# A change to a kernel

A Trainium2 kernel in raw Bass for eight cores. Each change is traced through the code before it is run; then its result is given, and at the end why.

## The inputs

From the reference program:

~~~python
kernel_name = 'mk_recurrent_d1_jaxref_1024_a8fac0'
~~~

The reference program's inputs, by name, type and shape, before any split over the cores:

~~~text
L0_attn_hidden_states: float32 [16, 2048, 1024]
L0_attn_x0_mu: float32 [1024]
L0_attn_x0_w: float32 [160, 1024]
L0_attn_x2_w: float32 [1024, 160]
L0_attn_x_bias: float32 [5, 1024]
L0_attn_r_w: float32 [512, 1024]
L0_attn_w_w1: float32 [64, 1024]
L0_attn_w_w2: float32 [512, 64]
L0_attn_w_b2: float32 [512]
L0_attn_k_w: float32 [512, 1024]
L0_attn_v_w: float32 [1024, 1024]
L0_attn_g_w: float32 [1024, 1024]
L0_attn_bonus: float32 [4, 128]
L0_attn_gn_w: float32 [1024]
L0_attn_gn_b: float32 [1024]
L0_attn_o_w: float32 [1024, 1024]
L0_ffn_w_gate: int32 [3072, 1024]
L0_ffn_w_up: int32 [3072, 1024]
L0_ffn_w_down: int32 [1024, 3072]
~~~

## The kernel

This version passes the check below. Parts that the changes do not touch are left out, as marked.

~~~python
import numpy as np
import concourse.bass as bass
import concourse.mybir as mybir
from concourse.bass_utils import run_bass_kernel_spmd
F32 = mybir.dt.float32
BF16 = mybir.dt.bfloat16
I32 = mybir.dt.int32
U8 = mybir.dt.uint8
AF = mybir.ActivationFunctionType
ALU = mybir.AluOpType
AX = mybir.AxisListType
B, L, D = 16, 2048, 1024
NCORES = 8
SPC = B // NCORES
T = 512
NMT = L // T
NST = T // 128
TH = T // 2
NC = D // 128
KD, VD, NH, DK, DV, CH = 512, 1024, 4, 128, 256, 32
GLR, LR, HHID = 64, 32, 3072
NHC = HHID // 128
EPS = 1e-5
INV127 = 1.0 / 127.0
NCH = T // CH
W33 = NCH * 33
def host_consts():
    t = np.arange(128)
    sel = np.tile((t[:, None] < t[None, :]).astype(np.uint8), (1, NH))
    ident = np.zeros((128, 64), np.int32)
    ident[t, t // 2] = np.where(t % 2, 0x3F800000, 0x3F80)
    return {"c_ident": ident, "c_sel": sel}
IR, IW, IK, IV, IG = 0, 1, 2, 3, 4
# ... lines 34 to 36 left out
    def lhsT_tiles(w):
        o, i = w.shape
        return np.ascontiguousarray(w.T.reshape(i // 128, 128, o).transpose(1, 0, 2))
    def halves(w):
        return np.stack([lhsT_tiles(w[0:512]), lhsT_tiles(w[512:1024])])
# ... lines 42 to 74 left out
WSHAPES = {
# ... lines 76 to 83 left out
    "w_gu": ([NHC, 128, 2, NC, 128], I32), "w_fd": ([2, 128, NHC, 512], I32),
    "c_ident": ([128, 64], I32), "c_sel": ([128, NH * 128], U8),
}
N_MT = SPC * NMT
LAST = N_MT - 1
NGU = 6
NWD = 5
RING = ["r", "k", "v0", "v1", "g0", "g1", "o0", "o1"]
LAST_CAST_GU = [3 if h < 6 else 2 + (h + h // 4) % 4 if h < 18 else 2 + 2 * (h % 2)
                for h in range(NHC)]
LAST_CAST_RING = [3, 3, 3, 3, 4, 4, 1, 1]
LAST_CAST = 5
XB0 = 4
MIX_POS = {IW: 0, IR: 1, IK: 2, IV: 3, IG: 4}
XIN_SLOT = {IW: 0, IR: 1, IK: 0, IV: 1, IG: 0}
def tally(uses):
    casts = plain = kept = 0
    for i, last in uses:
        if i <= last:
            casts += 1
            kept += i == last
        else:
            plain += 1
    return casts, plain, kept
def gu_chunk(it, hc):
    return hc if it % 2 == 0 else NHC - 1 - hc
def gu_loaded(it, hc):
    return it < N_MT and (it == 0 or hc >= NGU)
def gu_cast(it, hc):
    return gu_loaded(it, hc) and it <= LAST_CAST_GU[gu_chunk(it, hc)]
def gu_counts(it, hc):
    sl = gu_chunk(it, hc) % NGU
    return tally([(i, LAST_CAST_GU[gu_chunk(i, q)]) for i in range(it + 1)
                  for q in range(NHC) if (i, q) <= (it, hc)
                  and gu_chunk(i, q) % NGU == sl and gu_loaded(i, q)])
def ring_counts(it, j):
    return tally([(i, LAST_CAST_RING[h]) for i in range(it + 1)
                  for h in range(j % 4, 8, 4) if (i, h) <= (it, j)])
def wd_slot_of(half, g):
    return g if g < 3 else 3 + half
def wd_order(second):
    return (3, 0, 1, 2) if second else (0, 1, 2, 3)
def by_dma(it):
    return it >= XB0
def xn_pe(n):
    return min(n, 4 * (XB0 + 1))
def xn_dma(n):
    return n - xn_pe(n)
def og_pe(n):
    return min(n, 4 * XB0) + max(0, n - (4 * LAST + 2))
def og_dma(n):
    return n - og_pe(n)
def build_program():
    nc = bass.Bass("TRN2", target_bir_lowering=False,
                   dynamic_dma_scratch_size=4096)
    x_d = nc.dram_tensor("x", [SPC, L, D], F32, kind="ExternalInput").ap()
    out_d = nc.dram_tensor("out", [SPC, L, D], F32, kind="ExternalOutput").ap()
    wdr = {n: nc.dram_tensor(n, shp, dt, kind="ExternalInput").ap()
           for n, (shp, dt) in WSHAPES.items()}
    kept_gu = nc.dram_tensor("kept_gu", [NHC, 128, 2, NC, 128], BF16).ap()
    kept_ring = nc.dram_tensor("kept_ring", [8, 128, NC, 512], BF16).ap()
    kept_wd = nc.dram_tensor("kept_wd", [2, 3, 128, 6, 512], BF16).ap()
    ring_src = [wdr["w_r"], wdr["w_k"], wdr["w_v"][0], wdr["w_v"][1],
                wdr["w_g"][0], wdr["w_g"][1], wdr["w_o"][0], wdr["w_o"][1]]
    A = nc.alloc_sbuf_tensor
# ... lines 149 to 170 left out
    sb_k = A("sb_k", [128, NH, T], BF16)
    sb_ke = A("sb_ke", [128, NH, T], BF16)
    sb_x64 = A("sb_x64", [128, NH, T], BF16)
    sb_qt = A("sb_qt", [128, NH, T], BF16)
    sb_ks = A("sb_ks", [128, NH, T], BF16)
    sb_S = A("sb_S", [128, NH, DV], F32)
    sb_Sb = A("sb_Sb", [128, NH, DV], BF16)
# ... lines 178 to 188 left out
    sb_Gs = A("sb_Gs", [128, NH * NST, 4], F32)
    sb_G64 = A("sb_G64", [128, NH * NST, 4], F32)
# ... lines 191 to 226 left out
    PB = [nc.alloc_psum_tensor("PB%d" % i, [128, 512], F32) for i in range(8)]
    GB = [PB[0], PB[2]]
    UB = [PB[1], PB[3]]
    PM = PB[4:8]
# ... lines 231 to 237 left out
    def S(name):
        if name not in sems:
            sems[name] = nc.alloc_semaphore(name)
        return sems[name]
    (d_id, d_cst, d_x0w, d_x2w, d_w2c, d_gn) = (
        S("d_" + n) for n in ("id", "cst", "x0w", "x2w", "w2c", "gn"))
    d_x = [S("d_x0"), S("d_x1")]
    d_res = [S("d_res%d" % t) for t in range(NST)]
    d_out = [S("d_out%d" % t) for t in range(NST)]
    d_gu = [S("d_gu%d" % i) for i in range(NGU)]
    d_ring = [S("d_ring%d" % i) for i in range(4)]
# ... lines 249 to 259 left out
    (v_init, v_xnt, v_xnT, v_xin0, v_mx, v_xin, v_h, v_qk, v_dg, v_scan, v_suf,
     v_fac, v_S, v_o, v_sel, v_bn, v_og, v_sg, v_out) = (
         S("v_" + n) for n in (
             "init", "xnt", "xnT", "xin0", "mx", "xin", "h", "qk", "dg", "scan",
             "suf", "fac", "S", "o", "sel", "bn", "og", "sg", "out"))
    (t_xn, t_gu, t_x0, t_mx, t_w1, t_r, t_k, t_w2, t_dg, t_v, t_g, t_mt, t_ks,
     t_o, t_ow, t_wd, t_D, t_og, t_O) = (S("t_" + n) for n in (
         "xn", "gu", "x0", "mx", "w1", "r", "k", "w2", "dg", "v", "g", "mt",
         "ks", "o", "ow", "wd", "D", "og", "O"))
    p_ln, p_gn, p_mean, p_msq, p_var, p_ve = (
        S("p_" + n) for n in ("ln", "gn", "mean", "msq", "var", "ve"))
    d_rep = {n: S("d_rep%d" % n) for n in (IR, IK, IV, IG)}
    d_xp = [S("d_xp0"), S("d_xp1")]
    d_xt, d_og = [S("d_xt0"), S("d_xt1")], [S("d_og0"), S("d_og1")]
    d_wx = [S("d_wx0"), S("d_wx1")]
    p_init, v_lbn = S("p_init"), S("v_lbn")
    d_sel, v_ones, t_gnb, a_gnb, a_wx = (S("d_sel"), S("v_ones"), S("t_gnb"), S("a_gnb"), S("a_wx"))
    with nc.Block() as pre:
        first_x = d_x + d_xp
        all_sems = [s_ for s_ in sems.values() if s_ not in first_x + [d_id]]
        n_sp = len(all_sems) // 10
        @pre.sync
        def _(e):
            for j in range(NST):
                e.sem_clear(first_x[j])
                e.dma_start(x_first[j], x_d[0, j * 128:(j + 1) * 128, :]
                            ).then_inc(first_x[j], 16)
            for s_ in all_sems[:n_sp]:
                e.sem_clear(s_)
        @pre.gpsimd
        def _(e):
            for s_ in all_sems[n_sp::4]:
                e.sem_clear(s_)
        @pre.scalar
        def _(e):
            e.sem_clear(d_id)
            e.dma_start(sb_id[:].bitcast(I32), wdr["c_ident"]).then_inc(d_id, 16)
            for s_ in all_sems[n_sp + 1::4]:
                e.sem_clear(s_)
        @pre.vector
        def _(e):
            for s_ in all_sems[n_sp + 2::4]:
                e.sem_clear(s_)
        @pre.tensor
        def _(e):
            for s_ in all_sems[n_sp + 3::4]:
                e.sem_clear(s_)
    def tok(it, t):
        s, m = divmod(it, NMT)
        return s, slice(m * T + t * 128, m * T + (t + 1) * 128)
    def og_by_dma(it, t):
        return by_dma(it) and not (it == LAST and t >= 2)
    def ogT(it, t):
        if og_by_dma(it, t) and t % 2:
            return sb_q[:].rearrange("p h t -> p (h t)")[:, 0:1024].rearrange(
                "p (c t) -> p c t", c=NC)
        return sb_ogT[:]
    def wait_dma_pairs(e, pair, count):
        for p in range(2):
            if (count + 1 - p) // 2:
                e.wait_ge(pair[p], 16 * ((count + 1 - p) // 2))
    def wait_xn_blocks(e, n):
        wait_dma_pairs(e, d_xt, xn_dma(n))
        if not xn_dma(n):
            e.wait_ge(v_xnT, n)
    def wait_og_blocks(e, n):
        wait_dma_pairs(e, d_og, og_dma(n))
        e.wait_ge(a_ogT, og_pe(n))
    def out_banks(it, t):
        return PB[2:4] if it == LAST and t == 2 else P_o
    def d_unit(it, u):
        return u % 4, u // 4, u // 4 ^ it % 2
    def sync_program(e):
        def load_x(it, j):
            n = 4 * it + j
            s, ts = tok(it, j)
            if j < 2:
                e.wait_ge(t_v, 8 * it)
            else:
                e.wait_ge(v_xnt, n - 1)
            e.dma_start(x_ln[j % 2], x_d[s, ts, :]).then_inc(d_x[j % 2], 16)
        def load_res(it, t):
            s, ts = tok(it, t)
            if t < 2:
                e.wait_ge(t_g, 8 * (it + 1))
            else:
                e.wait_ge(t_D, 8 * it + 5)
            e.dma_start(res[t], x_d[s, ts, :]).then_inc(d_res[t], 16)
        def store_out(it, t):
            s, ts = tok(it, t)
            e.wait_ge(v_out, 4 * it + t + 1)
            if it == LAST and t == 3:
                e.dma_start(out_d[s, ts, 0:512], res[t][:, 0:512]
                            ).then_inc(d_out[t], 16)
                e.wait_ge(v_out, 4 * it + t + 2)
                e.dma_start(out_d[s, ts, 512:1024], res[t][:, 512:1024]
                            ).then_inc(d_out[t], 16)
                return
            e.dma_start(out_d[s, ts, :], res[t]).then_inc(d_out[t], 16)
        def replicate_x5(it, n):
            if n == IG:
                e.wait_ge(t_mx, 10 * it + 2 * MIX_POS[IR] + 2)
            else:
                e.wait_ge(a_x5, it + 1)
            for j in range(4):
                e.dma_start(x5_rep[n][32 * j:32 * j + 32, :], x5_src[n]
                            ).then_inc(d_rep[n], 16)
        def keep_gu(it, hc):
            h = gu_chunk(it, hc)
            if not gu_loaded(it, hc) or it != LAST_CAST_GU[h]:
                return
            e.wait_ge(d_gu[h % NGU], 16 * gu_counts(it, hc)[0])
            e.dma_start(kept_gu[h], sb_gu[:, h % NGU]
                        ).then_inc(k_gu[h % NGU], 16)
        def keep_ring(it, j):
            if it != LAST_CAST_RING[j]:
                return
            e.wait_ge(d_ring[j % 4], 32 * ring_counts(it, j)[0])
            e.dma_start(kept_ring[j], sb_ring[:, j % 4]
                        ).then_inc(k_ring[j % 4], 16)
        def keep_wd(half, g):
            if half and g < 2:
                e.wait_ge(d_wx[g], 32)
                e.dma_start(kept_wd[half, g], sb_ring[:, g, 0:6, :]
                            ).then_inc(k_wd[half][g], 16)
                return
            e.wait_ge(d_wd[g], 32 * (half + 1))
            e.dma_start(kept_wd[half, g], sb_wd[:, g]
                        ).then_inc(k_wd[half][g], 16)
        def transpose_xn(it, j):
            n = 4 * it + j
            e.wait_ge(v_xnt, n + 1)
            if j == 0:
                e.wait_ge(t_gu, NHC * it)
                e.wait_ge(v_xin, 5 * it)
            e.dma_start_transpose(sb_xnT[:, :, 128 * j:128 * j + 128],
                                  xnt[j % 2]).then_inc(d_xt[j % 2], 16)
        def transpose_og(it, t):
            if not og_by_dma(it, t):
                return
            e.wait_ge(v_og, 4 * it + t + 1)
            if t % 2:
                e.wait_ge(t_mt, 4 * it + 4)
                e.wait_ge(t_O, 4 * it + t - 1)
            else:
                e.wait_ge(t_O, 4 * it + max(t - 1, 0))
            e.dma_start_transpose(ogT(it, t), sb_gate[:, t, :]
                                  ).then_inc(d_og[t % 2], 16)
        def late_loop(it):
            nxt = it + 1 < N_MT
            if nxt:
                load_x(it + 1, 2)
                transpose_xn(it + 1, 0)
            load_res(it, 0)
            load_res(it, 1)
            if nxt:
                load_x(it + 1, 3)
                transpose_xn(it + 1, 1)
            transpose_og(it, 0)
            if nxt:
                transpose_xn(it + 1, 2)
            transpose_og(it, 1)
            if nxt:
                transpose_xn(it + 1, 3)
            load_res(it, 2)
            load_res(it, 3)
            store_out(it, 0)
            transpose_og(it, 2)
            store_out(it, 1)
            transpose_og(it, 3)
            if nxt:
                for hc in range(4):
                    keep_gu(it + 1, hc)
                keep_ring(it + 1, 0)
                keep_ring(it + 1, 1)
            store_out(it, 2)
            store_out(it, 3)
        e.dma_start(sb_sel[:], wdr["c_sel"]).then_inc(d_sel, 16)
        for it in range(N_MT):
            nxt = it + 1 < N_MT
# ... lines 440 to 447 left out
            keep_gu(it, 9)
            keep_ring(it, 2)
            for hc in range(10, 13):
                keep_gu(it, hc)
            keep_ring(it, 3)
            for hc in range(13, 17):
                keep_gu(it, hc)
            if it == 1:
                keep_wd(0, 0)
                keep_wd(0, 1)
                keep_wd(1, 2)
            keep_ring(it, 4)
            for hc in range(17, 22):
                keep_gu(it, hc)
            if nxt:
                load_x(it + 1, 0)
                load_x(it + 1, 1)
            keep_ring(it, 5)
            keep_gu(it, 22)
            keep_gu(it, 23)
# ... lines 468 to 474 left out
            if it == 0:
                keep_wd(0, 2)
            if nxt:
                load_x(it + 1, 3)
            keep_ring(it, 6)
            keep_ring(it, 7)
            if nxt:
                for hc in range(4):
# ... lines 483 to 485 left out
            if it == 0:
                keep_wd(1, 0)
                keep_wd(1, 1)
            store_out(it, 0)
# ... lines 490 to 497 left out
    def pool_program(e):
        def cast_gu(it, hc):
            if not gu_cast(it, hc):
                return
            n = it * NHC + hc
            h = gu_chunk(it, hc)
            sl = h % NGU
            if n >= NGU:
                e.wait_ge(t_gu, n - NGU + 1)
                kept = gu_counts(*divmod(n - NGU, NHC))[2]
                if kept:
                    e.wait_ge(k_gu[sl], 16 * kept)
            e.dma_start(sb_gu[:, sl], wdr["w_gu"][h],
                        max_dma_last_dim=8192).then_inc(d_gu[sl], 16)
        def cast_ring(it, j, p):
            if it > LAST_CAST_RING[j]:
                return
            sl = j % 4
            if p:
                e.dma_start(sb_ring[:, sl, 4:8], ring_src[j][:, 4:8],
                            max_dma_last_dim=8192).then_inc(d_ring[sl], 16)
                return
            if j < 2 and it == 1:
                e.wait_ge(t_D, 8)
                e.wait_ge(k_wd[1][j], 16)
            elif j < 2 and it:
                e.wait_ge(t_g, 8 * it - 4 + 4 * j)
            elif j < 4 and it:
                e.wait_ge(t_O, 4 * it)
            elif j == 4:
                e.wait_ge(t_r, it + 1)
            elif j == 5:
                e.wait_ge(t_k, it + 1)
            elif j >= 6:
                e.wait_ge(t_v, 8 * it + 4 * (j - 5))
            kept = ring_counts(it, j)[2] - (it == LAST_CAST_RING[j])
            if kept:
                e.wait_ge(k_ring[sl], 16 * kept)
            e.dma_start(sb_ring[:, sl, 0:4], ring_src[j][:, 0:4],
                        max_dma_last_dim=8192).then_inc(d_ring[sl], 16)
# ... lines 538 to 553 left out
        def ln_rstd(it, j):
# ... lines 555 to 568 left out
            e.tensor_scalar(out=lr[:, 0:1], in0=st[:, 0:1], scalar1=1.0 / D,
                            scalar2=None, op0=ALU.mult)
            e.tensor_scalar(out=lr[:, 1:2], in0=st[:, 1:2], scalar1=1.0 / D,
                            scalar2=EPS, op0=ALU.mult, op1=ALU.add
                            ).then_inc(p_mean, 1)
            e.wait_ge(p_mean, stats)
            e.tensor_tensor(out=lr[:, 2:3], in0=lr[:, 0:1], in1=lr[:, 0:1],
                            op=ALU.mult).then_inc(p_msq, 1)
            e.wait_ge(p_msq, stats)
            e.tensor_tensor(out=lr[:, 3:4], in0=lr[:, 1:2], in1=lr[:, 2:3],
# ... lines 579 to 582 left out
        def gn_rstd(it, t):
            n = 4 * it + t
            e.wait_ge(v_bn, n + 1)
            if n:
                e.wait_ge(v_og, n)
            e.tensor_scalar(out=sb_ve[:], in0=sb_mv[:, :, 1], scalar1=EPS,
                            scalar2=None, op0=ALU.add).then_inc(p_ve, 1)
            e.wait_ge(p_ve, n + 1)
            e.tensor_tensor(out=sb_rs[:], in0=sb_ve[:], in1=sb_mh[:],
                            op=ALU.pow).then_inc(p_gn, 1)
        e.memset(sb_mh[:], -0.5).then_inc(p_init, 1)
        cast_gu(0, 0)
        cast_gu(0, 1)
        ln_rstd(0, 0)
        e.dma_start(sb_wx0[:], wdr["w_x0"]).then_inc(d_x0w, 16)
        ln_rstd(0, 1)
        e.dma_start(gn_rows, wdr["w_gn"]).then_inc(d_gn, 16)
        ln_rstd(0, 2)
        cast_gu(0, 2)
        ln_rstd(0, 3)
        e.dma_start(sb_wx2[:], wdr["w_x2"]).then_inc(d_x2w, 16)
        e.dma_start(sb_ww1[:], wdr["w_w1"]).then_inc(d_x2w, 16)
        cast_gu(0, 3)
        cast_ring(0, 0, 0)
        cast_ring(0, 0, 1)
        cast_gu(0, 4)
        cast_gu(0, 5)
        e.dma_start(sb_ww2[:], wdr["w_w2"]).then_inc(d_w2c, 16)
        e.dma_start(sb_u[:], wdr["w_u"]).then_inc(d_w2c, 16)
        cast_gu(0, 6)
        cast_gu(0, 7)
        cast_gu(0, 8)
        cast_ring(0, 1, 0)
        cast_gu(0, 9)
        cast_gu(0, 10)
        cast_ring(0, 1, 1)
        cast_gu(0, 11)
        cast_gu(0, 12)
        cast_ring(0, 2, 0)
        cast_gu(0, 13)
        cast_ring(0, 2, 1)
        cast_gu(0, 14)
        cast_ring(0, 3, 0)
        cast_gu(0, 15)
        cast_ring(0, 3, 1)
        cast_gu(0, 16)
        cast_ring(0, 4, 0)
        cast_gu(0, 17)
        cast_gu(0, 18)
        cast_ring(0, 4, 1)
        cast_gu(0, 19)
        cast_wd(0, 0, 0)
        cast_gu(0, 20)
        cast_ring(0, 5, 0)
        cast_gu(0, 21)
        cast_gu(0, 22)
        cast_ring(0, 5, 1)
        cast_gu(0, 23)
        cast_wd(0, 0, 1)
        for g in range(1, 4):
            cast_wd(0, g, 0)
            cast_wd(0, g, 1)
        for it in range(N_MT):
            nxt = it + 1 < N_MT
            if it:
                for hc in range(NGU, 8):
                    if it == 1:
                        cast_ring(1, hc - NGU, 0)
                        cast_ring(1, hc - NGU, 1)
                    cast_gu(it, hc)
                for j in range(2, 6):
                    for p in range(2):
                        cast_ring(it, j, p)
                        cast_gu(it, 4 * j + 2 * p)
                        cast_gu(it, 4 * j + 2 * p + 1)
            else:
                for j in (6, 7):
# ... lines 660 to 684 left out
    def scalar_program(e):
        def load_gu(it, hc):
            if not gu_loaded(it, hc) or gu_cast(it, hc):
                return
            h = gu_chunk(it, hc)
            sl = h % NGU
            kept = gu_counts(it, hc)[2]
            if it <= LAST_CAST + 1:
                e.wait_ge(k_gu[sl], 16 * kept)
            e.dma_start(sb_gu[:, sl], kept_gu[h]).then_inc(l_gu[sl], 16)
        def load_ring(it, j):
            if it >= N_MT or it <= LAST_CAST_RING[j]:
                return
            sl = j % 4
            kept = ring_counts(it, j)[2]
            if it <= LAST_CAST + 1:
                e.wait_ge(k_ring[sl], 16 * kept)
            e.dma_start(sb_ring[:, sl], kept_ring[j]).then_inc(l_ring[sl], 16)
        def load_wd(it, g):
            if it == 0:
                return
            half = 1 - it % 2
            e.wait_ge(t_wd, 3 * it + g + 1)
            if it == 1:
                e.wait_ge(k_wd[0][g], 16)
                e.wait_ge(k_wd[1][g], 16)
            e.dma_start(sb_wd[:, g], kept_wd[half, g]).then_inc(l_wd[g], 16)
        def load_moved_wd(g):
            e.wait_ge(t_wd, g + 1)
            e.wait_ge(k_wd[0][g], 16)
            e.wait_ge(k_wd[1][g], 16)
            e.dma_start(sb_wd[:, g], kept_wd[1, g]).then_inc(l_wd[g], 16)
        def ln_stat(it, j):
            n = 4 * it + j
            src = x_ln[j % 2]
            e.wait_ge(d_x[j % 2], 16 * (n // 2))
            e.wait_ge(p_ln, n - 3)
            e.wait_ge(v_h, NHC * it)
            e.drain()
            e.activation(out=junk, in_=src, func=AF.Copy,
                         bias=0.0, scale=1.0, accum_out=sb_ls[:, j, 0:1])
            e.drain()
            e.activation(out=junk, in_=src, func=AF.Square,
                         accum_out=sb_ls[:, j, 1:2]).then_inc(a_stat, 1)
        def silu_gu(it, hc):
            p = hc % 2
            n = it * NHC + hc
            e.wait_ge(t_gu, n + 1)
            if n >= 2:
                e.wait_ge(v_h, n - 1)
            e.activation(out=sb_scr[:, p, :], in_=GB[p][:], func=AF.Silu,
                         bias=0.0, scale=INV127).then_inc(a_silu, 1)
            load_gu(*divmod(n + NGU, NHC))
        def silu_down(it, u):
            t, _, half = d_unit(it, u)
            e.wait_ge(t_D, 8 * it + u + 1)
            if u == 0 and it:
                e.wait_ge(v_sg, 4 * it)
            e.activation(out=gff[:, t * D + half * 512:t * D + half * 512 + 512],
                         in_=PB[u % 2][:], func=AF.Silu, bias=0.0, scale=INV127
                         ).then_inc(a_D, 1)
        def copy_ksT(it, t):
            e.wait_ge(t_ks, 4 * it + t + 1)
            e.activation(out=sb_ksT[:].rearrange("p h t -> p (h t)"),
                         in_=P_tr[:, 0:512], func=AF.Copy, bias=0.0, scale=1.0
                         ).then_inc(a_ksT, 1)
        def copy_ogT(it, t):
            n = 4 * it + t
            if og_by_dma(it, t):
                return
            e.wait_ge(t_og, og_pe(n + 1))
            if n:
                e.wait_ge(t_O, n)
            e.activation(out=sb_ogT[:].rearrange("p c t -> p (c t)"), in_=P_og,
                         func=AF.Copy, bias=0.0, scale=1.0).then_inc(a_ogT, 1)
# ... lines 760 to 798 left out
        def copy_gn(k):
            dst = (sb_gnw, sb_gnb)[k // 2][:]
            e.wait_ge(t_gnb, k + 1)
            e.activation(out=dst[:, 512 * (k % 2):512 * (k % 2) + 512],
                         in_=PM[k % 2][:], func=AF.Copy, bias=0.0, scale=1.0
                         ).then_inc(a_gnb, 1)
# ... lines 805 to 815 left out
        for it in range(N_MT):
# ... lines 817 to 839 left out
            if it:
                e.wait_ge(t_ow, 4 * it)
                e.wait_ge(v_fac, it)
            for j in range(4):
                e.wait_ge(t_r, it + 1)
# ... lines 845 to 878 left out
            for half in range(2):
# ... lines 880 to 885 left out
                load_ring(it + 1, half)
            for t in range(NST):
                if nxt and t < 3:
                    ln_stat(it + 1, t + 1)
# ... lines 890 to 908 left out
    def vector_program(e):
        def make_h(it, hc):
            p = hc % 2
            n = it * NHC + hc
            e.wait_ge(a_silu, n + 1)
            if hc == 0 and it:
                e.wait_ge(t_D, 8 * it)
            e.scalar_tensor_tensor(out=sb_hall[:, gu_chunk(it, hc), :], in0=UB[p][:],
                                   scalar=INV127, in1=sb_scr[:, p, :],
                                   op0=ALU.mult, op1=ALU.mult).then_inc(v_h, 1)
        def ln_xnt(it, j):
            n = 4 * it + j
            e.wait_ge(p_ln, n + 1)
            if n >= 2:
                wait_dma_pairs(e, d_xt, xn_dma(n - 1))
                if not xn_dma(n - 1):
                    e.wait_ge(t_xn, n - 1)
            e.tensor_scalar(out=xnt[j % 2],
                            in0=x_ln[j % 2] if it else x_first[j],
                            scalar1=sb_lr[:, j, 0:1], op0=ALU.subtract,
                            scalar2=sb_lr[:, j, 4:5], op1=ALU.mult
                            ).then_inc(v_xnt, 1)
        def copy_xnT(it, j):
            n = 4 * it + j
            e.wait_ge(t_xn, n + 1)
            if j == 0 and it:
                e.wait_ge(t_gu, NHC * it)
            e.tensor_copy(out=sb_xnT[:, :, j * 128:(j + 1) * 128],
                          in_=P_tr.rearrange("p (c t) -> p c t", c=NC)
                          ).then_inc(v_xnT, 1)
        def shift_and_xin0(it):
            if it and it % NMT == 0:
                e.wait_ge(t_ow, 4 * it)
                e.memset(sb_stash[:], 0.0)
                e.memset(sb_S[:].rearrange("p h v -> p (h v)"), 0.0)
                e.memset(sb_Sb[:].rearrange("p h v -> p (h v)"), 0.0)
            if it == 0:
                e.wait_ge(d_cst, 32)
                e.wait_ge(v_xnT, 4)
            elif by_dma(it - 1):
                wait_xn_blocks(e, 4 * (it + 1))
            e.drain()
            e.tensor_tensor(out=sb_dT[:, :, 0:1], in0=sb_stash[:],
                            in1=sb_xnT[:, :, 0:1], op=ALU.subtract)
            e.tensor_tensor(out=sb_dT[:, :, 1:T], in0=sb_xnT[:, :, 0:T - 1],
                            in1=sb_xnT[:, :, 1:T], op=ALU.subtract)
            e.drain()
            e.tensor_copy(out=sb_stash[:], in_=sb_xnT[:, :, T - 1:T])
            for c in range(NC):
                e.tensor_scalar(out=sb_xin[:, 1, c, :], in0=sb_dT[:, c, :],
                                scalar1=sb_x0mu[:, c:c + 1], scalar2=None,
                                op0=ALU.mult)
            e.drain()
            e.tensor_tensor(out=sb_xin[:, 1], in0=sb_xin[:, 1], in1=sb_xnT[:],
                            op=ALU.add).then_inc(v_xin0, 1)
        def mix_half(it, n, half):
            k = MIX_POS[n]
            p = XIN_SLOT[n]
            e.wait_ge(t_mx, 10 * it + 2 * k + half + 1)
            if half == 0:
                if n == IW:
                    if it:
                        e.wait_ge(t_g, 8 * it)
                        e.wait_ge(d_out[0], 16 * it)
                        e.wait_ge(d_out[1], 16 * it)
                elif n == IR:
                    e.wait_ge(t_x0, it + 1)
                elif n == IK:
                    e.wait_ge(t_w1, it + 1)
                elif n == IV:
                    e.wait_ge(t_r, it + 1)
                else:
                    e.wait_ge(t_k, it + 1)
            for j in range(4):
                c = 4 * half + j
                e.scalar_tensor_tensor(out=sb_xin[:, p, c, :], in0=PM[j][:],
                                       scalar=sb_xb[:, n, c:c + 1],
                                       in1=sb_dT[:, c, :], op0=ALU.add,
                                       op1=ALU.mult).then_inc(v_mx, 1)
        def mix_sum(it, n):
            p = XIN_SLOT[n]
            e.drain()
            e.tensor_tensor(out=sb_xin[:, p], in0=sb_xin[:, p], in1=sb_xnT[:],
                            op=ALU.add).then_inc(v_xin, 1)
        def bcast(g):
            return g.unsqueeze(2).broadcast_to([128, NH * NCH, CH])
        def chunks(x):
            return x[:].rearrange("p h (c j) -> p (h c) j", j=CH)
        def flat(x):
            return x[:].rearrange("p h t -> p (h t)")
        def qk_product(it):
            e.wait_ge(a_q, 4 * it + 4)
            e.wait_ge(a_k, 4 * it + 4)
            if it:
                e.wait_ge(t_mt, 4 * it)
            e.tensor_tensor(out=flat(sb_x64), in0=flat(sb_q), in1=flat(sb_k),
                            op=ALU.mult).then_inc(v_qk, 1)
        def clear_pads(it):
            e.wait_ge(d_rep[IG], 64 * (it + 1))
            e.memset(sb_wc[:, :, :, 0:1], 0.0)
            e.memset(smask, 1.0)
            e.drain()
            e.memset(smask.rearrange("p (c j) -> p c j", j=33)[:, :, 0:1], 0.0)
        def copy_diag(it):
            e.wait_ge(t_dg, it + 1)
            e.tensor_copy(out=sb_diag[:], in_=PM[3][:, 0:16]).then_inc(v_dg, 1)
        def factors(it):
            for h in range(NH):
                e.wait_ge(a_we, 4 * it + h + 1)
                w1d = sb_wc[:, h].rearrange("p c j -> p (c j)")
                e.tensor_tensor_scan(out=w1d, data0=smask, data1=w1d,
                                     initial=0.0, op0=ALU.mult, op1=ALU.add
                                     ).then_inc(v_scan, 1)
            e.drain()
            if it:
                e.wait_ge(t_og, og_pe(4 * it))
                wait_dma_pairs(e, d_og, og_dma(4 * it))
            for h in range(NH):
                e.tensor_tensor(out=suf[:, h], in0=sb_wc[:, h, :, 1:33],
                                in1=sb_wc[:, h, :, 32:33].broadcast_to(
                                    [128, NCH, 32]),
                                op=ALU.subtract).then_inc(v_suf, 1)
            e.wait_ge(a_exE, 4 * it + 4)
            e.tensor_tensor(out=flat(sb_q), in0=flat(sb_q), in1=flat(sb_qt),
                            op=ALU.mult)
            e.wait_ge(a_exI, 4 * it + 4)
            e.tensor_tensor(out=flat(sb_ke), in0=flat(sb_ke), in1=flat(sb_k),
                            op=ALU.mult)
            e.wait_ge(a_dd, it + 1)
            e.tensor_copy(out=sb_Gp[:, :, 1:2], in_=dd4[:, :, 0:1])
            e.tensor_copy(out=sb_Gs[:, :, 2:3], in_=dd4[:, :, 3:4])
            e.tensor_copy(out=sb_G64[:, :, 0:1], in_=dd4[:, :, 1:2])
            e.tensor_copy(out=sb_G64[:, :, 3:4], in_=dd4[:, :, 2:3])
            e.tensor_tensor(out=sb_Gp[:, :, 2:3], in0=dd4[:, :, 0:1],
                            in1=dd4[:, :, 1:2], op=ALU.mult)
            e.tensor_tensor(out=sb_Gs[:, :, 1:2], in0=dd4[:, :, 2:3],
                            in1=dd4[:, :, 3:4], op=ALU.mult)
            e.drain()
            e.tensor_tensor(out=sb_Gp[:, :, 3:4], in0=sb_Gp[:, :, 2:3],
                            in1=dd4[:, :, 2:3], op=ALU.mult)
            e.tensor_tensor(out=sb_Gs[:, :, 0:1], in0=sb_Gs[:, :, 1:2],
                            in1=dd4[:, :, 1:2], op=ALU.mult)
            e.tensor_tensor(out=sb_GS[:].unsqueeze(2), in0=sb_Gp[:, :, 2:3],
                            in1=sb_Gs[:, :, 1:2], op=ALU.mult)
            e.wait_ge(a_exS, 4 * it + 4)
            e.tensor_tensor(out=flat(sb_k), in0=flat(sb_k), in1=flat(sb_ks),
                            op=ALU.mult)
            make_h(it, 17)
            make_h(it, 18)
        def cross_factors(it):
            e.drain()
            def half_blocks(x, half):
                return x[:].rearrange("p h (b f j) -> p (h b) f j", f=2, j=64
                                      )[:, :, half, :].rearrange(
                                          "p b (c j) -> p b c j", j=CH)
            for half, src in ((0, sb_k), (1, sb_q)):
                e.tensor_tensor(out=half_blocks(sb_x64, half),
                                in0=half_blocks(src, half),
                                in1=sb_G64[:, :, 2 * half:2 * half + 2
                                           ].unsqueeze(3).broadcast_to(
                                               [128, NH * NST, 2, CH]),
                                op=ALU.mult)
            e.tensor_tensor(out=chunks(sb_qt), in0=chunks(sb_q),
                            in1=bcast(sb_Gp[:].rearrange("p b c -> p (b c)")),
                            op=ALU.mult)
            e.tensor_tensor(out=chunks(sb_ks), in0=chunks(sb_k),
                            in1=bcast(sb_Gs[:].rearrange("p b c -> p (b c)")),
                            op=ALU.mult).then_inc(v_fac, 1)
        def select_scores(it, t):
            e.wait_ge(t_mt, 4 * it + t + 1)
            if it == 0 and t == 0:
                e.wait_ge(d_sel, 16)
            e.copy_predicated(out=sb_mt[:].rearrange("p h t -> p (h t)"),
                              mask=sb_sel[:], data=P_mt[:]).then_inc(v_sel, 1)
        def update_state(it, t):
            e.wait_ge(t_ow, 4 * it + t + 1)
            for h in range(NH):
                e.scalar_tensor_tensor(
                    out=sb_S[:, h, :], in0=sb_S[:, h, :],
                    scalar=sb_GS[:, 4 * h + t:4 * h + t + 1],
                    in1=P_w[h // 2][:, 256 * (h % 2):256 * (h % 2) + 256],
                    op0=ALU.mult, op1=ALU.add)
            e.drain()
            e.tensor_copy(out=sb_Sb[:].rearrange("p h v -> p (h v)"),
                          in_=sb_S[:].rearrange("p h v -> p (h v)")
                          ).then_inc(v_S, 1)
        def evac_o(it, t):
            for h in range(NH):
                if h % 2 == 0:
                    e.wait_ge(t_o, 8 * it + 2 * t + h // 2 + 1)
                i = e.scalar_tensor_tensor(
                    out=o_sb[:, 256 * h:256 * h + 256],
                    in0=sb_v[:, t, 256 * h:256 * h + 256],
                    scalar=sb_diag[:, 4 * t + h:4 * t + h + 1],
                    in1=P_o[h // 2][:, 256 * (h % 2):256 * (h % 2) + 256],
                    op0=ALU.mult, op1=ALU.add)
                if h % 2:
                    i.then_inc(v_o, 1)
        def group_stats(it, t):
            e.drain()
            for h in range(NH):
                e.bn_stats(out=sb_bs[:, h, :], in_=o_sb[:, 256 * h:256 * h + 256])
            e.drain()
            for h in range(NH):
                i = e.bn_aggr(out=sb_mv[:, h, :], in_=sb_bs[:, h, :])
            i.then_inc(v_bn, 1)
        def group_norm(it, t):
            n = 4 * it + t
            e.wait_ge(p_gn, n + 1)
            for h in range(NH):
                e.tensor_scalar(out=z_sb[:, 256 * h:256 * h + 256],
                                in0=o_sb[:, 256 * h:256 * h + 256],
                                scalar1=sb_mv[:, h, 0:1], op0=ALU.subtract,
                                scalar2=sb_rs[:, h:h + 1], op1=ALU.mult)
            e.drain()
            if n == 0:
                e.wait_ge(a_gnb, 4)
            e.tensor_tensor(out=z_sb, in0=z_sb, in1=sb_gnw[:], op=ALU.mult)
            e.drain()
            e.tensor_tensor(out=z_sb, in0=z_sb, in1=sb_gnb[:], op=ALU.add)
            e.drain()
            e.wait_ge(a_g, 8 * it + 8)
            e.tensor_tensor(out=sb_gate[:, t, :], in0=z_sb, in1=sb_gate[:, t, :],
                            op=ALU.mult).then_inc(v_og, 1)
        def output(it, t):
            if t >= 2:
# ... lines 1135 to 1153 left out
            for half in range(2):
                i = e.tensor_tensor(
                    out=sg_sb[:, 512 * half:512 * half + 512],
                    in0=po[half][:],
                    in1=gff[:, t * D + 512 * half:t * D + 512 * half + 512],
                    op=ALU.mult)
            i.then_inc(v_sg, 1)
            e.drain()
            e.wait_ge(d_res[t], 16 * (it + 1))
            e.tensor_tensor(out=res[t], in0=res[t], in1=sg_sb[:, :],
# ... lines 1164 to 1166 left out
        def first_stat(j):
            e.wait_ge(d_x[j] if j < 2 else d_xp[j - 2], 16)
            e.bn_stats(out=sb_bs[:, 2 * (j % 2), :], in_=x_first[j][:, 0:512])
            e.bn_stats(out=sb_bs[:, 2 * (j % 2) + 1, :],
                       in_=x_first[j][:, 512:1024])
            e.drain()
            e.bn_aggr(out=sb_lr[:, j, 0:2],
                      in_=sb_bs[:, 2 * (j % 2):2 * (j % 2) + 2, :].rearrange(
                          "p a b -> p (a b)")).then_inc(v_lbn, 1)
# ... lines 1176 to 1188 left out
        e.memset(sb_Gp[:].rearrange("p b c -> p (b c)"), 1.0)
        e.memset(sb_Gs[:].rearrange("p b c -> p (b c)"), 1.0)
        e.memset(sb_G64[:].rearrange("p b c -> p (b c)"), 1.0)
        e.memset(sb_S[:].rearrange("p h v -> p (h v)"), 0.0)
        e.memset(sb_Sb[:].rearrange("p h v -> p (h v)"), 0.0)
        e.drain().then_inc(v_init, 1)
        for it in range(N_MT):
            nxt = it + 1 < N_MT
# ... lines 1197 to 1203 left out
            mix_half(it, IR, 0)
            make_h(it, 6)
            make_h(it, 7)
            mix_half(it, IR, 1)
            mix_sum(it, IR)
            make_h(it, 8)
            make_h(it, 9)
            mix_half(it, IK, 0)
            make_h(it, 10)
            make_h(it, 11)
            mix_half(it, IK, 1)
            mix_sum(it, IK)
            make_h(it, 12)
            make_h(it, 13)
            qk_product(it)
            clear_pads(it)
            mix_half(it, IV, 0)
            make_h(it, 14)
            mix_half(it, IV, 1)
            make_h(it, 15)
            copy_diag(it)
            mix_sum(it, IV)
            make_h(it, 16)
            factors(it)
            cross_factors(it)
            mix_half(it, IG, 0)
            make_h(it, 19)
            make_h(it, 20)
            mix_half(it, IG, 1)
            mix_sum(it, IG)
            make_h(it, 21)
            make_h(it, 22)
            make_h(it, 23)
            if nxt:
                ln_xnt(it + 1, 0)
            select_scores(it, 0)
            for t in range(NST):
                evac_o(it, t)
                update_state(it, t)
                if nxt and not by_dma(it):
                    copy_xnT(it + 1, t)
                group_stats(it, t)
                if t < 3:
                    select_scores(it, t + 1)
                if nxt and t < 3:
                    ln_xnt(it + 1, t + 1)
# ... lines 1250 to 1259 left out
    def tensor_program(e):
        def warm(k):
            for _ in range(k):
                e.matmul(PM[0][:, 0:128], sb_id[:], sb_id[:], start=True,
                         stop=True)
        def xn_transpose(it, j):
            n = 4 * it + j
            e.wait_ge(v_xnt, n + 1)
            if it:
                e.wait_ge(a_ksT, 4 * (it - 1) + j + 1)
            elif j >= 2:
                e.wait_ge(v_xnT, n - 1)
            dst = P_tr if it else P_first[j % 2]
            for c in range(NC):
                i = e.transpose(dst[:, c * 128:(c + 1) * 128],
                                xnt[j % 2][:, c * 128:(c + 1) * 128], sb_id[:])
            i.then_inc(t_xn, 1)
# ... lines 1277 to 1301 left out
        def wait_ring(it, j):
            casts, plain, _ = ring_counts(it, j)
            if it <= LAST_CAST_RING[j]:
                e.wait_ge(d_ring[j % 4], 32 * casts)
            else:
                e.wait_ge(l_ring[j % 4], 16 * plain)
        def wait_wd(it, second, g):
            if it == 0 and second and g < 2:
                e.wait_ge(d_wx[g], 32)
            elif it == 0:
                e.wait_ge(d_wd[wd_slot_of(second, g)],
                          64 if second and g < 3 else 32)
            elif it == 1 and not second and g < 2:
                e.wait_ge(l_wd[g], 16)
            elif second and g < 3:
                e.wait_ge(l_wd[g], 16 * it + (16 if g < 2 else 0))
        def wd_place(it, half, g):
            if it == 0 and half and g < 2:
                return sb_ring[:, g, 0:6, :]
            return sb_wd[:, wd_slot_of(half, g)]
# ... lines 1322 to 1341 left out
                if n == IW:
                    x5 = sb_x5[32 * j:32 * j + 32, 1, :]
                else:
                    x5 = x5_rep[n][32 * j:32 * j + 32, :]
                i = e.matmul(PM[j][:], sb_wx2[32 * j:32 * j + 32, n, half, :],
                             x5, start=True, stop=True,
                             tile_position=(32 * j, 0))
            i.then_inc(t_mx, 1)
        def wait_xin(it, n):
            e.wait_ge(v_xin, 5 * it + MIX_POS[n] + 1)
        def scores(it, t):
            if t == 0:
                e.wait_ge(v_fac, it + 1)
                e.wait_ge(v_h, NHC * (it + 1))
            else:
                e.wait_ge(v_sel, 4 * it + t)
            b = 128 * t
            for h in range(NH):
                o0 = 128 * h
                for c in range(4):
                    q0 = b + 32 * c
                    e.matmul(P_mt[32 * c:32 * c + 32, o0 + 32 * c:o0 + 32 * c + 32],
                             sb_ke[:, h, q0:q0 + 32], sb_q[:, h, q0:q0 + 32],
                             start=True, stop=True, tile_position=(0, 32 * c),
                             skip_group_check=True)
                for c in range(2):
                    q0 = b + 32 * c
                    e.matmul(P_mt[32 * c:32 * c + 32, o0 + 64:o0 + 128],
                             sb_x64[:, h, q0:q0 + 32],
                             sb_x64[:, h, b + 64:b + 128],
                             start=True, stop=True, tile_position=(0, 32 * c),
                             skip_group_check=True)
                for c in (2, 0):
                    q0 = b + 32 * c
                    i = e.matmul(P_mt[32 * c:32 * c + 32,
                                      o0 + 32 * c + 32:o0 + 32 * c + 64],
                                 sb_k[:, h, q0:q0 + 32],
                                 sb_q[:, h, q0 + 32:q0 + 64],
                                 start=True, stop=True, tile_position=(0, 32 * c),
                                 skip_group_check=True)
            i.then_inc(t_mt, 1)
        def ks_transpose(it, t):
            if t == 0:
                e.wait_ge(v_h, NHC * (it + 1))
            elif it + 1 < N_MT and not by_dma(it):
                e.wait_ge(v_xnT, 4 * (it + 1) + t)
            else:
                e.wait_ge(a_ksT, 4 * it + t)
            for h in range(NH):
                i = e.transpose(P_tr[:, h * 128:(h + 1) * 128],
                                sb_ks[:, h, 128 * t:128 * t + 128], sb_id[:])
            i.then_inc(t_ks, 1)
        def out_and_kv(it, t):
            e.wait_ge(v_sel, 4 * it + t + 1)
            e.wait_ge(a_ksT, 4 * it + t + 1)
            if t:
                e.wait_ge(v_S, 4 * it + t)
                e.wait_ge(v_o, 8 * it + 2 * t)
                if t == 3:
                    e.wait_ge(v_sg, 4 * it + 1)
            for h in range(NH):
                po = P_o[h // 2][:, 256 * (h % 2):256 * (h % 2) + 256]
                vv = sb_v[:, t, h * 256:(h + 1) * 256]
                if t == 0:
                    e.wait_ge(a_g, 8 * it + 5 + h // 2)
                e.matmul(po, sb_mt[:, h, :], vv, start=True, stop=False,
                         skip_group_check=True)
                i = e.matmul(po, sb_qt[:, h, 128 * t:128 * t + 128],
                             sb_Sb[:, h, :], start=False, stop=True,
                             skip_group_check=True)
                if h % 2:
                    i.then_inc(t_o, 1)
            if t >= 2:
                wait_og_blocks(e, 4 * it + t - 1)
            for h in range(NH):
                pw = P_w[h // 2][:, 256 * (h % 2):256 * (h % 2) + 256]
                if t == 0:
                    e.wait_ge(a_g, 8 * it + 7 + h // 2)
                i = e.matmul(pw, sb_ksT[:, h, :],
                             sb_v[:, t, h * 256:(h + 1) * 256],
                             start=True, stop=True, skip_group_check=True)
            i.then_inc(t_ow, 1)
        def down_first(it, u):
            if u >= 2:
                e.wait_ge(a_D, 8 * it + u - 1)
            down_products(it, u, 0)
            down_products(it, u, 1)
        def down_second(it, u):
            down_products(it, u, 2)
            down_products(it, u, 3).then_inc(t_D, 1)
        def og_transpose(it, t):
            if og_by_dma(it, t):
                return
            s = min(t + 1, 3)
            e.wait_ge(v_og, 4 * it + t + 1)
            e.wait_ge(v_S, 4 * it + s + 1)
            if t == 3 or (it == LAST and t == 2):
                e.wait_ge(a_ogT, og_pe(4 * it + t))
            for c in range(NC):
                i = e.transpose(P_og[:, c * 128:(c + 1) * 128],
                                sb_gate[:, t, c * 128:(c + 1) * 128], sb_id[:])
            i.then_inc(t_og, 1)
# ... lines 1444 to 1468 left out
        def spread_gn(k):
            if k:
                e.wait_ge(a_gnb, k)
            for j in range(2):
                e.matmul(PM[j][:], gn_ones, gn_rows[:, k + j, :], start=True,
                         stop=True).then_inc(t_gnb, 1)
# ... lines 1475 to 1480 left out
        for it in range(N_MT):
# ... lines 1482 to 1657 left out
        src = wts[nm] if nm in wts else cons[nm]
# ... lines 1659 to 1668 left out
~~~

## The check

Each version is built for the chip and then run in the instruction-level simulator with its race detector on. The run must end, and the outputs must be finite and agree with the reference within bounds. A version can fail by a data race, a semaphore race, a deadlock, NaN or inf, wrong values, a read of memory that it has not written, or a refusal by the build. The simulator fills memory that was never written with NaN and refuses most reads of bytes that still belong to an earlier tile.

## Change 1, to the kernel above

~~~diff
--- before.py
+++ after.py
@@ -93,7 +93,7 @@
                 for h in range(NHC)]
 LAST_CAST_RING = [3, 3, 3, 3, 4, 4, 1, 1]
 LAST_CAST = 5
-XB0 = 4
+XB0 = 0
 MIX_POS = {IW: 0, IR: 1, IK: 2, IV: 3, IG: 4}
 XIN_SLOT = {IW: 0, IR: 1, IK: 0, IV: 1, IG: 0}
 def tally(uses):
@@ -271,6 +271,7 @@
     d_rep = {n: S("d_rep%d" % n) for n in (IR, IK, IV, IG)}
     d_xp = [S("d_xp0"), S("d_xp1")]
     d_xt, d_og = [S("d_xt0"), S("d_xt1")], [S("d_og0"), S("d_og1")]
+    v_x64, v_ks = S("v_x64"), S("v_ks")
     d_wx = [S("d_wx0"), S("d_wx1")]
     p_init, v_lbn = S("p_init"), S("v_lbn")
     d_sel, v_ones, t_gnb, a_gnb, a_wx = (S("d_sel"), S("v_ones"), S("t_gnb"), S("a_gnb"), S("a_wx"))
@@ -424,6 +425,8 @@
             load_res(it, 2)
             load_res(it, 3)
             store_out(it, 0)
+            keep_ring(it, 6)
+            keep_ring(it, 7)
             transpose_og(it, 2)
             store_out(it, 1)
             transpose_og(it, 3)
@@ -603,10 +606,10 @@
         e.dma_start(sb_wx2[:], wdr["w_x2"]).then_inc(d_x2w, 16)
         e.dma_start(sb_ww1[:], wdr["w_w1"]).then_inc(d_x2w, 16)
         cast_gu(0, 3)
+        cast_gu(0, 4)
+        cast_gu(0, 5)
         cast_ring(0, 0, 0)
         cast_ring(0, 0, 1)
-        cast_gu(0, 4)
-        cast_gu(0, 5)
         e.dma_start(sb_ww2[:], wdr["w_w2"]).then_inc(d_w2c, 16)
         e.dma_start(sb_u[:], wdr["w_u"]).then_inc(d_w2c, 16)
         cast_gu(0, 6)
@@ -940,8 +943,6 @@
             if it and it % NMT == 0:
                 e.wait_ge(t_ow, 4 * it)
                 e.memset(sb_stash[:], 0.0)
-                e.memset(sb_S[:].rearrange("p h v -> p (h v)"), 0.0)
-                e.memset(sb_Sb[:].rearrange("p h v -> p (h v)"), 0.0)
             if it == 0:
                 e.wait_ge(d_cst, 32)
                 e.wait_ge(v_xnT, 4)
@@ -1006,6 +1007,9 @@
         def clear_pads(it):
             e.wait_ge(d_rep[IG], 64 * (it + 1))
             e.memset(sb_wc[:, :, :, 0:1], 0.0)
+            if it and it % NMT == 0:
+                e.memset(sb_S[:].rearrange("p h v -> p (h v)"), 0.0)
+                e.memset(sb_Sb[:].rearrange("p h v -> p (h v)"), 0.0)
             e.memset(smask, 1.0)
             e.drain()
             e.memset(smask.rearrange("p (c j) -> p c j", j=33)[:, :, 0:1], 0.0)
@@ -1062,17 +1066,20 @@
                                       )[:, :, half, :].rearrange(
                                           "p b (c j) -> p b c j", j=CH)
             for half, src in ((0, sb_k), (1, sb_q)):
-                e.tensor_tensor(out=half_blocks(sb_x64, half),
-                                in0=half_blocks(src, half),
-                                in1=sb_G64[:, :, 2 * half:2 * half + 2
-                                           ].unsqueeze(3).broadcast_to(
-                                               [128, NH * NST, 2, CH]),
-                                op=ALU.mult)
+                i = e.tensor_tensor(out=half_blocks(sb_x64, half),
+                                    in0=half_blocks(src, half),
+                                    in1=sb_G64[:, :, 2 * half:2 * half + 2
+                                               ].unsqueeze(3).broadcast_to(
+                                                   [128, NH * NST, 2, CH]),
+                                    op=ALU.mult)
+            i.then_inc(v_x64, 1)
+        def state_factors(it):
+            e.drain()
+            e.tensor_tensor(out=chunks(sb_ks), in0=chunks(sb_k),
+                            in1=bcast(sb_Gs[:].rearrange("p b c -> p (b c)")),
+                            op=ALU.mult).then_inc(v_ks, 1)
             e.tensor_tensor(out=chunks(sb_qt), in0=chunks(sb_q),
                             in1=bcast(sb_Gp[:].rearrange("p b c -> p (b c)")),
-                            op=ALU.mult)
-            e.tensor_tensor(out=chunks(sb_ks), in0=chunks(sb_k),
-                            in1=bcast(sb_Gs[:].rearrange("p b c -> p (b c)")),
                             op=ALU.mult).then_inc(v_fac, 1)
         def select_scores(it, t):
             e.wait_ge(t_mt, 4 * it + t + 1)
@@ -1213,10 +1220,10 @@
             make_h(it, 11)
             mix_half(it, IK, 1)
             mix_sum(it, IK)
+            clear_pads(it)
             make_h(it, 12)
             make_h(it, 13)
             qk_product(it)
-            clear_pads(it)
             mix_half(it, IV, 0)
             make_h(it, 14)
             mix_half(it, IV, 1)
@@ -1234,6 +1241,7 @@
             make_h(it, 21)
             make_h(it, 22)
             make_h(it, 23)
+            state_factors(it)
             if nxt:
                 ln_xnt(it + 1, 0)
             select_scores(it, 0)
@@ -1351,7 +1359,7 @@
             e.wait_ge(v_xin, 5 * it + MIX_POS[n] + 1)
         def scores(it, t):
             if t == 0:
-                e.wait_ge(v_fac, it + 1)
+                e.wait_ge(v_x64, it + 1)
                 e.wait_ge(v_h, NHC * (it + 1))
             else:
                 e.wait_ge(v_sel, 4 * it + t)
@@ -1382,6 +1390,7 @@
             i.then_inc(t_mt, 1)
         def ks_transpose(it, t):
             if t == 0:
+                e.wait_ge(v_ks, it + 1)
                 e.wait_ge(v_h, NHC * (it + 1))
             elif it + 1 < N_MT and not by_dma(it):
                 e.wait_ge(v_xnT, 4 * (it + 1) + t)
@@ -1392,6 +1401,8 @@
                                 sb_ks[:, h, 128 * t:128 * t + 128], sb_id[:])
             i.then_inc(t_ks, 1)
         def out_and_kv(it, t):
+            if t == 0:
+                e.wait_ge(v_fac, it + 1)
             e.wait_ge(v_sel, 4 * it + t + 1)
             e.wait_ge(a_ksT, 4 * it + t + 1)
             if t:
~~~

### Trace

1. The hunks in order.
 - `XB0 = 4` becomes `XB0 = 0`: touches `by_dma`, `xn_pe`, `og_pe`, and so `d_xt`, `d_og`, `sb_xnT`, `ogT`.
 - New semaphores `v_x64`, `v_ks`.
 - `late_loop` gains `keep_ring(it, 6)` and `keep_ring(it, 7)`: `kept_ring`, `k_ring[2]`, `k_ring[3]`.
 - Pool prologue: `cast_gu(0, 4)` and `cast_gu(0, 5)` move before `cast_ring(0, 0, ...)`.
 - The memsets of `sb_S` and `sb_Sb` move from `shift_and_xin0` to `clear_pads`.
 - `cross_factors` is split: `sb_x64` with `v_x64`; then `state_factors` writes `sb_ks` with `v_ks` and `sb_qt` with `v_fac`.
 - `clear_pads` is called before `make_h(it, 12)`; `state_factors` is called after `make_h(it, 23)`.
 - `scores` waits on `v_x64`, `ks_transpose` at t = 0 on `v_ks`, `out_and_kv` at t = 0 on `v_fac`.

2. Counts with `XB0 = 0`. N_MT = 2 * 4 = 8 and LAST = 7. `xn_pe(n)` = min(n, 4), so only the four blocks of iteration 0 go through the PE, and `xn_dma(8)` = 4. `og_pe(n)` = max(0, n - 30), so only blocks 30 and 31 go through the PE. The first DMA block of xn is n = 4, with j = 0 on `d_xt[0]`; `wait_dma_pairs` with count 1 asks `d_xt[0]` for 16 and nothing of `d_xt[1]`. Parity agrees. For count 4 it asks 32 of each, which blocks 4, 6 and 5, 7 give. The arithmetic holds at the first trip, and at the last: 28 blocks give 14 on each.

3. Do `ln_xnt(1, j)` and `transpose_xn(1, j)` wait in a circle? `ln_xnt(1, 0)` has n = 4: `xn_dma(3)` = 0, so it waits `t_xn` at 3. `ln_xnt(1, 2)` has n = 6: `xn_dma(5)` = 1, so `d_xt[0]` at 16, from `transpose_xn(1, 0)`, which waits `v_xnt` at 5, `t_gu` at 24 and `v_xin` at 5. All precede it. No circle there, provided the sync queue issues these transposes in iteration 0.

4. New semaphores. `v_x64` and `v_ks` are made by `S(...)` before `all_sems` is formed, so one of the four clearing slices or the sync slice clears each inside the `pre` block. Each is raised once per iteration and waited at `it + 1`. Closed.

5. The split of `cross_factors`. `scores` reads `sb_ke`, `sb_q`, `sb_x64`, `sb_k`; the last vector writes to these come before or at the increment of `v_x64`, with `e.drain()` opening `cross_factors`. `state_factors` only reads `sb_k` and `sb_q`, so it may run beside `scores`. The transposes read `sb_ks` after `v_ks`; the products read `sb_qt` after `v_fac`, which is raised by the instruction that writes `sb_qt`. The t = 1 to 3 transposes follow the t = 0 wait on the same queue. Is the next iteration's scalar write into the factors ordered? `e.wait_ge(t_ow, 4 * it)` and `e.wait_ge(v_fac, it)` cover it, and `v_fac` now follows both reads. Closed.

6. State memsets. At it = 4 the wait `e.wait_ge(t_ow, 4 * it)` stays in `shift_and_xin0`, earlier on the vector queue, so the PE reads of `sb_Sb` in iteration 3 are over. The PE reads the zeros in `out_and_kv(4, 0)` after `v_fac` at 5, behind several drains. Closed. `clear_pads` keeps its wait on `d_rep[IG]`; where `smask` lives is left out, so its earlier move cannot be settled further.

7. Pool prologue. `cast_gu(0, 4)` and `(0, 5)` have n < NGU = 6, so no wait; they write slots 4 and 5, distinct from the ring. The exchange leaves the per-slot counts alone.

8. The sync queue. The body of the loop in `sync_program` contains, after lines left out (468 to 474), `if it == 0: keep_wd(0, 2)`, then `load_x(it + 1, 3)`, `keep_ring(it, 6)`, `keep_ring(it, 7)`, and later `if it == 0: keep_wd(1, 0)`, `keep_wd(1, 1)`, `store_out(it, 0)`. `late_loop` contains the same `load_x(it + 1, 3)` and `store_out(it, 0)`. Both are thus alternatives for one iteration: running both would load and store the same tiles twice. The call of `late_loop` is in left-out lines, so both cases for iteration 0 are taken.

9. Case one: iteration 0 takes `late_loop`, as `by_dma(0)` = True suggests. `late_loop` has `keep_ring` for 6 and 7, whose last cast is at iteration 1, but no `keep_wd`. The only other printed calls of `keep_wd` are under `if it == 1`: `(0, 0)`, `(0, 1)`, `(1, 2)`. Then `keep_wd(0, 2)`, `keep_wd(1, 0)`, `keep_wd(1, 1)` are issued by nothing printed. Who waits for them? Pool, at it = 1, in `cast_ring(1, 0, 0)`: `e.wait_ge(t_D, 8)` and `e.wait_ge(k_wd[1][j], 16)` with j = 0. `k_wd[1][0]` is raised only in `keep_wd(1, 0)`, so it stays 0. Pool stands before `cast_gu(1, 6)`. That gate/up chunk is then never cast, and everything that needs `d_gu[...]` for it stops as well. `load_moved_wd(0)` and `load_wd(1, 2)` on the scalar queue name the same missing counts.

10. Case two: iteration 0 does not take `late_loop`. Then nothing printed issues `transpose_xn(1, j)`, which is called only there. `shift_and_xin0(1)` runs `elif by_dma(it - 1): wait_xn_blocks(e, 4 * (it + 1))`, that is `d_xt[0]` and `d_xt[1]` at 32; `ln_xnt(1, 2)` waits `d_xt[0]` at 16 even earlier. `copy_xnT(1, t)` is skipped by `not by_dma(it)`. The vector queue stops for good.

11. Could something fail earlier in iteration 0? `transpose_og(0, 1)` writes into `sb_q` after `t_mt` at 4, when all scores of iteration 0 are read, and after `v_og` at 2, behind `state_factors` on the vector queue. `transpose_og(0, 0)` reads `sb_gate` after `v_og` at 1. Of transposes in flight together the Trainium skill warns about two different streams; all of these are on the sync queue. No earlier race shows.

12. Weighing: the missing `keep_wd` writes leave `k_wd[1][0]` at 0 while Pool waits for 16, on every schedule; the alternative placement of the branch ends in a wait on `d_xt` that nothing raises. The unseen `smask` address is a lesser doubt. The forecast is a deadlock at the start of iteration 1.

Verdict before the run: it deadlocks (chance of passing: 4 in 100).

### Result

The version deadlocked.

~~~text
DeadlockException: Deadlock detected!
simulate(): machine quiescent with 5 timeline(s) still parked — deadlock:
  Core 0: PL is stuck at I-958 (EventSemaphore, just before kernel.py:554): k_wd0_2 (Sem156) is 0 and must be >= 16. Nothing found on this core adds to it.
  Core 0: PE is stuck at I-7832 (EventSemaphore, just before kernel.py:1337): d_wd2 (Sem128) is 32 and must be >= 64. PL I-959 (DMACopy, kernel.py:554) would add 16, but comes 1 instruction after I-958, where PL is stuck; 1 more instruction would add to it.
  Core 0: SP is stuck at I-267 (EventSemaphore, just before kernel.py:396): v_xnt (Sem177) is 7 and must be >= 8. DVE I-3889 (TensorScalarPtr, kernel.py:929) would add 1, but comes 3 instructions after I-3886, where DVE is stuck; 24 more instructions would add to it.
  Core 0: DVE is stuck at I-3886 (EventSemaphore, just before kernel.py:929): p_ln (Sem214) is 7 and must be >= 8. PL I-970 (TensorTensor, kernel.py:584) would add 1, but comes 12 instructions after I-958, where PL is stuck; 24 more instructions would add to it.
  Core 0: ACT is stuck at I-1808 (EventSemaphore, just before kernel.py:746): t_D (Sem211) is 4 and must be >= 5. PE I-7838 (Matmult, kernel.py:1337) would add 1, but comes 6 instructions after I-7832, where PE is stuck; 59 more instructions would add to it.
~~~

## Trying a fix

Step 9 found it: iteration 0 takes `late_loop`, so `keep_wd(0, 2)`, `keep_wd(1, 0)` and `keep_wd(1, 1)` are never issued. Pool stops even earlier than named there, on `k_wd0_2` at 0 of 16; `d_wd2` holds PE at 32 of 64. `late_loop` has to issue all three.

~~~diff
--- before.py
+++ after.py
@@ -408,4 +408,6 @@
                                   ).then_inc(d_og[t % 2], 16)
         def late_loop(it):
+            if it == 0:
+                keep_wd(0, 2)
             nxt = it + 1 < N_MT
             if nxt:
@@ -425,4 +427,7 @@
             load_res(it, 2)
             load_res(it, 3)
+            if it == 0:
+                keep_wd(1, 0)
+                keep_wd(1, 1)
             store_out(it, 0)
             keep_ring(it, 6)
~~~

`keep_wd(0, 2)` now precedes `transpose_xn(1, 3)`, where SP stood, and needs only the prologue's 32 on `d_wd[2]`. Pool can then refill slot 2 and raise `p_ln`. The other two follow `load_res(0, 3)`, before Pool needs `k_wd[1][0]` and `k_wd[1][1]` in iteration 1. Each count rises once, by 16. The main risk is a hidden second fault, in the earlier `clear_pads` with its unprinted `smask` address or in the early transposes into `sb_ogT`. Chance of passing: 80 in 100.

The patched version passed the check.

The pass, in the simulator and not on a chip, confirms that `late_loop` needed the missing stores. The patch cures the fault: it issues them with their waits and increments, and gives up no part of the change. The two hunks ran together, so neither is proven alone. That iteration 0 takes `late_loop` rested on a left-out call; `transpose_xn`, where SP stood, has its only printed calls there.

## Why change 1 failed

The rule comes from the code and the message: a wait needs an increment that some queue really issues. Before the change, with `XB0 = 4`, iteration 0 took the branch that holds all three `keep_wd` calls under `if it == 0`; the test that picks the branch is left out, so this is inferred. A chip would hang too (not run); the Trainium skill's page on debugging hangs names unsatisfiable semaphore waits as a cause.

The trace in hindsight. Step 9 decided it: it named the three lost calls, and what it says of them and of `k_wd[1][0]` staying 0 is right. It then followed a later wait first. "Pool stands before `cast_gu(1, 6)`" is false: Pool stood earlier, on `k_wd0_2`. Step 12's "while Pool waits for 16", said of `k_wd[1][0]`, and its "deadlock at the start of iteration 1" are false likewise: `t_D` was 4 of iteration 0's 8. The wait on `k_wd0_2` lies in left-out lines of `cast_wd`. Steps 8 to 10 rested on the left-out call of `late_loop`; the result fits case one. The patched version supplies the later `k_wd[1][0]` count too. The `smask` doubt in step 6 is settled for the simulator only, by the patched version's pass.

To carry over. When a constant moves an iteration from one branch of a queue's program to another, list every call that the old branch makes for that iteration, and check that each semaphore count it raised, if something still waits for it, is still raised, in the new branch or elsewhere.
